# A change to a kernel

A Trainium2 kernel in raw Bass. Each change is traced through the code before it is run; then its result is given, and at the end why.

## The inputs

The reference program's inputs, by name, type and shape:

~~~text
x: float32 [16, 64, 256]
ctx_768: float32 [16, 1024, 192]
L0_xattn_Wq: float32 [256, 256]
L0_xattn_bq: float32 [256]
L0_xattn_Wk: float32 [256, 192]
L0_xattn_bk: float32 [256]
L0_xattn_Wv: float32 [256, 192]
L0_xattn_bv: float32 [256]
L0_attn_w_qkv: float32 [256, 768]
L0_attn_ln_w: float32 [256]
L0_attn_w_proj: float32 [256, 256]
L0_ffn_gate_w: float32 [8, 256]
L0_ffn_w1: float32 [8, 256, 704]
L0_ffn_w2: float32 [8, 704, 256]
L0_ffn_w3: float32 [8, 256, 704]
L0_ffn_sw1: float32 [256, 384]
L0_ffn_sw2: float32 [384, 256]
L0_ffn_sw3: float32 [256, 384]
L1_xattn_Wq: float32 [256, 256]
L1_xattn_bq: float32 [256]
L1_xattn_Wkv: float32 [512, 192]
L1_xattn_bkv: float32 [512]
L1_xattn_Wo: float32 [256, 256]
L1_xattn_bo: float32 [256]
L1_attn_attention_mask: int32 [4, 512]
L1_attn_ln_attn_g: float32 [256]
L1_attn_ln_attn_b: float32 [256]
L1_attn_Wq: float32 [256, 256]
L1_attn_bq: float32 [256]
L1_attn_Wk: float32 [256, 256]
L1_attn_bk: float32 [256]
L1_attn_Wv: float32 [256, 256]
L1_attn_bv: float32 [256]
L1_attn_ln_conv_g: float32 [256]
L1_attn_ln_conv_b: float32 [256]
L1_attn_conv_w: float32 [256, 64, 4]
L1_attn_conv_b: float32 [256]
L1_attn_ln_boom_g: float32 [256]
L1_attn_ln_boom_b: float32 [256]
L1_attn_Wb: float32 [1024, 256]
L1_attn_bb: float32 [1024]
L1_attn_Wu: float32 [256, 1024]
L1_attn_bu: float32 [256]
L1_ffn_router_W: float32 [256, 8]
L1_ffn_router_b: float32 [8]
L1_ffn_W1: float32 [8, 256, 1024]
L1_ffn_b1: float32 [8, 1024]
L1_ffn_W2: float32 [8, 1024, 256]
L1_ffn_b2: float32 [8, 256]
L2_xattn_Wq: float32 [256, 512]
L2_xattn_Wk: float32 [192, 512]
L2_xattn_Wv: float32 [192, 512]
L2_xattn_Wo: float32 [512, 256]
L2_xattn_bo: float32 [256]
L2_attn_theta_log: float32 [128]
L2_attn_nu_log: float32 [128]
L2_attn_gamma_log: float32 [128]
L2_attn_B_re: float32 [128, 256]
L2_attn_B_im: float32 [128, 256]
L2_attn_C_re: float32 [256, 128]
L2_attn_C_im: float32 [256, 128]
L2_attn_D: float32 [256]
L2_ffn_Wg: float32 [256, 8]
L2_ffn_bg: float32 [8]
L2_ffn_W1: float32 [8, 256, 1024]
L2_ffn_W2: float32 [8, 256, 1024]
L2_ffn_W3: float32 [8, 1024, 256]
L3_xattn_Wq: float32 [256, 512]
L3_xattn_Wk: float32 [192, 512]
L3_xattn_Wv: float32 [192, 512]
L3_xattn_Wo: float32 [512, 256]
L3_xattn_bo: float32 [256]
L3_attn_in_proj_w: float32 [256, 1024]
L3_attn_conv_w: float32 [512, 1, 3]
L3_attn_conv_b: float32 [512]
L3_attn_x_proj_w: float32 [512, 544]
L3_attn_dt_proj_w: float32 [512, 512]
L3_attn_dt_proj_b: float32 [512]
L3_attn_out_proj_w: float32 [512, 256]
L3_attn_A_log: float32 [512, 16]
L3_attn_D_param: float32 [512]
L3_ffn_k0: bool [512, 1024]
L3_ffn_k1: bool [1024, 1024]
L3_ffn_k2: bool [1024, 256]
L3_ffn_s0: float32 []
L3_ffn_s1: float32 []
L3_ffn_s2: float32 []
~~~

## The kernel

This version passes the check below. Parts that the changes do not touch are left out, as marked.

~~~python
import concourse.bass as bass
from concourse import mybir
from contextlib import ExitStack
F32 = mybir.dt.float32
BF16 = mybir.dt.bfloat16
U8 = mybir.dt.uint8
I32 = mybir.dt.int32
ALU = mybir.AluOpType
ACT = mybir.ActivationFunctionType
AX = mybir.AxisListType
P = 128
B, S, D = 16, 64, 256
T = B * S
NT = T // P
DC = D // P
# ... lines 16 to 18 left out
HALF = 512
class Chip:
    SEMS = 24
    def __init__(self, nc):
        self.nc = nc
        self.sets = [[nc.alloc_semaphore(f"stage_{s}_{n}") for n in range(self.SEMS)] for s in range(2)]
        self.stages = self.names = 0
        self.folded = nc.alloc_semaphore("residual_folded")
        self.abs_ready = nc.alloc_semaphore("abs_ready")
        self.rows_cleared = nc.alloc_semaphore("rows_cleared")
# ... lines 29 to 34 stand in the diff
        self.mine = list(chip.sets[chip.stages % 2])
        self.other = chip.sets[(chip.stages + 1) % 2]
        self.first = chip.stages == 0
        chip.stages += 1
        self.stack = ExitStack()
# ... lines 40 to 44 left out
    def sbuf(self, *shape, dtype=F32):
        self.chip.names = n = self.chip.names + 1
        return self.stack.enter_context(self.nc.sbuf_tensor(f"buf{n}", list(shape), dtype))
    def psum(self, *shape):
        self.chip.names = n = self.chip.names + 1
        return self.stack.enter_context(self.nc.psum_tensor(f"acc{n}", list(shape), F32))
    def sems(self, n):
        return [self.mine.pop() for _ in range(n)]
# ... lines 53 to 61 left out
def begin(chip, X, xn, xnT, ident, loads, sets=()):
    layer_norm(chip, X, xnT, ident, keep=xn, sets=sets, loads=loads)
class Chain:
    def __init__(self, eng, sem, base=0):
        self.eng, self.sem, self.base, self.n = eng, sem, base, 0
    def link(self, ins):
        self.n += 1
        ins.then_inc(self.sem, 1)
        self.eng.wait_ge(self.sem, self.base + self.n)
def layer_norm(chip, src, dstT, ident, eps=1e-5, keep=None, gain=None, sets=(), loads=()):
    nc = chip.nc
    with Stage(chip) as st:
# ... lines 74 to 77 left out
        xn = keep if keep is not None else st.sbuf(P, NT, D)
        turned = [[st.psum(P, HALF) for h in range(2)] for c in range(DC)]
# ... lines 80 to 82 left out
        block = st.block()
# ... lines 84 to 152 left out
def matmul_jobs(chip, jobs, loads, setup=None, nbanks=6, then=None):
    nc = chip.nc
    with Stage(chip) as st:
        banks = [st.psum(P, HALF) for _ in range(nbanks)]
        loaded, prepared, filled, act_done, dve_done, steps, act_steps, pool_steps = st.sems(8)
        done = {"act": act_done, "dve": dve_done, "steps": steps, "act_steps": act_steps, "pool_steps": pool_steps}
        then = then or {}
        turn, counts = [], {"act": 0, "dve": 0}
        for _, _, on, _ in jobs:
            counts[on] += 1
            turn.append(counts[on])
        block = st.block()
        @block.sync
        def _(sync):
            st.clear_other_set(sync)
            for dst, src in loads[0::2]:
                sync.dma_start(dst, src).then_inc(loaded, 16)
        @block.tensor
        def _(pe):
# ... lines 172 to 175 left out
            for n, (pairs, (r, w), on, write) in enumerate(jobs):
                if n >= nbanks:
                    before = jobs[n - nbanks][2]
# ... lines 179 to 212 left out
            def _(pool):
                then["pool"](pool, done)
def rows(r):
    return r if isinstance(r, slice) else slice(0, r)
def copy_out(dst):
    def write(eng, acc):
        return eng.copy(dst, acc) if is_scalar_engine(eng) else eng.tensor_copy(dst, acc)
    return write
def is_scalar_engine(eng):
    return eng.engine == mybir.EngineType.Activation
def halves(h):
    return slice(h * HALF, (h + 1) * HALF)
def lru(chip, X, xn, xnT, ident, w):
    nc = chip.nc
    HID = 128
    with ExitStack() as es:
        def sb(*shape):
            chip.names = n = chip.names + 1
            return es.enter_context(nc.sbuf_tensor(f"lru{n}", list(shape), F32))
# ... lines 232 to 248 left out
            def _(sync):
                st.clear_other_set(sync)
# ... lines 251 to 288 left out
        jobs = []
        for dst, wt in ((re[0], Bre), (im[0], Bim)):
            for h in range(2):
                def write(eng, acc, dst=dst, h=h):
                    return eng.activation(dst[:, halves(h)], acc, ACT.Copy, scale=g[:, 0:1])
# ... lines 294 to 299 left out
            def _(sync):
                st.clear_other_set(sync)
# ... lines 302 to 319 left out
        jobs = []
        for j in range(NT):
            def write(eng, acc, j=j):
                return eng.tensor_tensor(X[:, j, :], X[:, j, :], acc, ALU.add)
# ... lines 324 to 329 left out
        block = st.block()
        @block.vector
        def _(dve):
            for dst, value in sets:
                dve.memset(dst, value).then_inc(cleared, 1)
            dve.wait_ge(cleared, len(sets))
# ... lines 336 to 346 left out
        turned, written = st.sems(2)
        block = st.block()
        @block.sync
        def _(sync):
            st.clear_other_set(sync)
# ... lines 352 to 361 left out
        def _(dve):
            for j in range(NT):
                dve.wait_ge(turned, j + 1)
                write(dve, j, banks[j % 4][:, 0:D]).then_inc(written, 1)
def buffers(chip, es):
    def sb(*shape, dtype=F32):
        chip.names = n = chip.names + 1
        return es.enter_context(chip.nc.sbuf_tensor(f"buf{n}", list(shape), dtype))
    return sb
def tile(j):
    return slice(j * P, (j + 1) * P)
def binary_mlp(chip, X, xn, xnT, ident, w):
    F = 1024
    FC = F // P
    with ExitStack() as es:
        sb = buffers(chip, es)
        W0, W1, W2 = sb(P, DC, F), sb(P, FC, F), sb(P, FC, D)
# ... lines 379 to 390 left out
                def _(sync):
                    st.clear_other_set(sync)
                @block.scalar
                def _(act):
                    act.activation(W2[:, :, :], k2[:, :, :], ACT.Copy, scale=2.0, bias=-1.0)
                    act.activation(W1[:, 0:4, :], k1[:, 0:4, :], ACT.Copy, scale=2.0, bias=-1.0)
# ... lines 397 to 404 left out
            def write(eng, acc):
                if is_scalar_engine(eng):
                    return eng.activation(dst, acc, ACT.Relu, scale=sc[:, n:n + 1])
                return eng.tensor_scalar(dst, acc, sc[:, n:n + 1], 0.0, ALU.mult, ALU.max)
            return write
        jobs = []
        for n, (wt, src, kc, dst) in enumerate(((W0, xnT, DC, h1), (W1, h1, FC, h2))):
# ... lines 412 to 418 left out
            def write(eng, acc, j=j):
                return eng.scalar_tensor_tensor(out=X[:, j, :], in0=acc, scalar=sc[:, 2:3], in1=X[:, j, :],
                                                op0=ALU.mult, op1=ALU.add)
# ... lines 422 to 424 left out
    K, F = 4, 1024
# ... lines 426 to 428 left out
        sb = buffers(chip, es)
        H = sb(P, NT, D)
        aT = sb(P, DC, T)
        ones = sb(1, P)
# ... lines 433 to 452 left out
                    def write(eng, acc, c=c, h=h):
                        return eng.activation(convT[:, c, halves(h)], acc, ACT.Identity, bias=cb[:, c:c + 1])
# ... lines 455 to 459 left out
        layer_norm(chip, H, aT, ident, gain=(w["ln_attn_g"], w["ln_attn_b"]))
# ... lines 461 to 468 left out
                        def write(eng, acc, dst=dst, n=n, m=m, h=h):
                            b = bqkv[:, n, m:m + 1]
                            if is_scalar_engine(eng):
                                return eng.activation(dst[:, m, halves(h)], acc, ACT.Identity, bias=b)
                            return eng.tensor_scalar(dst[:, m, halves(h)], acc, b, None, ALU.add)
# ... lines 474 to 480 left out
                def _(sync):
                    st.clear_other_set(sync)
# ... lines 483 to 499 left out
        layer_norm(chip, H, aT, ident, gain=(w["ln_boom_g"], w["ln_boom_b"]))
        g = sb(P, FC, T)
        jobs = []
        for h in range(2):
            for m in range(FC):
                def write(eng, acc, m=m, h=h):
                    return eng.activation(g[:, m, halves(h)], acc, ACT.Gelu, bias=bb[:, m:m + 1])
                jobs.append(([(Wb[:, c, tile(m)], aT[:, c, halves(h)]) for c in range(DC)], (P, HALF), "act", write))
        matmul_jobs(chip, jobs, [])
        jobs = []
        for j in range(NT):
            def write(eng, acc, j=j):
                eng.tensor_tensor(X[:, j, :], X[:, j, :], H[:, j, :], ALU.add).then_inc(chip.folded, 1)
                eng.wait_ge(chip.folded, j + 1)
                return eng.tensor_tensor(X[:, j, :], X[:, j, :], acc, ALU.add)
# ... lines 515 to 517 left out
E = 8
def peeled(eng, n, first=1, last=0):
    yield from range(first)
    if n - last > first:
        with eng.Fori(first, n - last) as i:
            yield i
    yield from range(n - last, n)
def later(step, least):
    return step >= least if isinstance(step, int) else True
# ... lines 527 to 529 left out
        sb = buffers(chip, es)
# ... lines 531 to 533 left out
        ones = sb(1, P)
        begin(chip, X, xn, xnT, ident, loads + [(lower[:, :], w["lower"].partition_broadcast(P))],
              [(ones[:, :], 1.0)])
        jobs = []
        for j in range(NT):
            def write(eng, acc, j=j):
                return eng.tensor_copy(logits[:, j, :], acc)
# ... lines 541 to 549 left out
            def _(sync):
                st.clear_other_set(sync)
            @block.scalar
            def _(act):
                act.wait_ge(shifted, 1)
                act.activation(ex[:, :, :], ex[:, :, :], ACT.Exp).then_inc(exp_done, 1)
# ... lines 556 to 580 left out
TILES = 26
def routing_tables(sb, w):
    tables = {"tri": sb(P, P), "lower": sb(P, E * E), "tile_rows": sb(P, TILES), "tile_no": sb(P, TILES)}
    return tables, [(t[:, :], w[n] if n == "tri" else w[n].partition_broadcast(P)) for n, t in tables.items()]
def routed_experts(chip, X, xn, xnT, ident, choice, chosen, K, tables, width, gated, loads_of, shared=None):
    nc = chip.nc
    bias = not gated
    M = -(-width // P)
    last = width - (M - 1) * P
    UP = 2 if gated else 1
    RING = 4
    with ExitStack() as es:
        sb = buffers(chip, es)
        pos, picked = sb(P, NT, E), sb(P, NT, E)
        before = sb(P, NT + 1, E)
        count, tiles, base, grid = sb(P, E), sb(P, E), sb(P, E), sb(P, TILES * E)
        tri, lower, tile_rows, tile_no = (tables[n] for n in ("tri", "lower", "tile_rows", "tile_no"))
        ones, tile_expert = sb(P, P), sb(P, TILES)
        expert_int, rounds_int = sb(1, TILES, dtype=I32), sb(1, 1, dtype=I32)
        row, scale = sb(P, K, NT), sb(P, K, NT)
# ... lines 601 to 606 left out
        flat = "p j e -> p (j e)"
        jobs = [([(ones[:, :], before[:, NT, :])], (P, E), "dve", copy_out(count[:, :])),
                ([(tri[:, :], chosen[:, :, :].rearrange(flat)), (ones[:, :], before[:, 0:NT, :].rearrange(flat))],
                 (P, NT * E), "dve", copy_out(pos[:, :, :].rearrange(flat)))]
        matmul_jobs(chip, jobs, [], setup=prefixes)
# ... lines 612 to 615 left out
            def _(sync):
                st.clear_other_set(sync)
# ... lines 618 to 652 left out
        with Stage(chip) as st:
# ... lines 654 to 671 left out
            if shared:
                s1, s3, s2, hid_s = shared
                MS = s2.shape[1]
# ... lines 675 to 702 left out
                def tokens(n, x):
                    wait_past(sync, turned, n - 1)
                    sync.dma_start(rows_in[x][:, :], chip.sent[bass.ds(n, 1)].rearrange("o p d -> (o p) d")
                                   ).then_inc(row_in[x], 16)
# ... lines 707 to 776 left out
            def _(act):
                def take_out(n, x):
                    act.wait_ge(turned, n + 1)
                    wait_past(act, up_filled, (n - 1) * M)
                    act.copy(taken[x][:, :, :], acc_turn[:, :, :]).then_inc(taken_ready, 1)
# ... lines 782 to 817 left out
            def _(dve):
# ... lines 819 to 864 left out
                for j in range(NT):
                    if j % 2 == 0:
                        dve.wait_ge(gathered[j // 2], got + 32 * K)
                    for k in range(K):
                        if k:
                            dve.wait_ge(weighed, (3 if K == 2 else 1) + j + 1)
                        dve.scalar_tensor_tensor(out=X[:, j, :], in0=back[:, j, k, :], scalar=scale[:, k, j:j + 1],
                                                 in1=X[:, j, :], op0=ALU.mult, op1=ALU.add
                                                 ).then_inc(weighed if k == 0 else hid_ready, 1)
def shared_and_routed(chip, X, xn, xnT, ident, w):
    HID, SH = 704, 384
    with ExitStack() as es:
        sb = buffers(chip, es)
        choice, chosen, gate = sb(P, NT, E), sb(P, NT, E), sb(P, DC, E)
        MS = SH // P
# ... lines 880 to 892 left out
        routed_experts(chip, X, xn, xnT, ident, choice, chosen, 2, tables, HID, True, loads_of, (s1, s3, s2, hid_s))
def top1_experts(chip, X, xn, xnT, ident, w):
    with ExitStack() as es:
        sb = buffers(chip, es)
        choice, chosen, gate, gb = sb(P, NT, E), sb(P, NT, E), sb(P, DC, E), sb(1, E)
        tables, table_loads = routing_tables(sb, w)
        route(chip, X, xn, xnT, ident, gate, gb, 1, "all", w, choice, chosen,
              [(gate[:, :, :], w["router_W"]), (gb[:, :], w["router_b"])] + table_loads)
        def loads_of(x, e, Wup, Wdn, b_up, b_dn):
            one = bass.ds(e, 1)
            return ([(Wup[x][0][:, :, :], w["W1"][one].rearrange("o p k n -> p (o k) n"))],
                    [(b_up[x][:, :], w["b1"][one].rearrange("o p m -> p (o m)")),
                     (Wdn[x][:, :, :], w["W2"][one].rearrange("o p k n -> p (o k) n")),
# ... lines 906 to 1065 stand in the diff
    R = HT * S
    N = heads // HT
    BL = 2 if N > 1 else 4
    U = BL * N
    PAIR = 2 * N
    ROUNDS, G = B // BL, B * N
    K1 = q1.shape[0]
    NB = 2 if N > 1 else 4
    with Stage(chip) as st:
# ... lines 1075 to 1086 left out
        acc_m0, acc_m1, acc_y = acc_my[:, 0:R], acc_my[0:C1, R:2 * R], acc_my[:, D:2 * D]
        ctx_in = st.sems(NB)
        (ones_ready, staged, scores_ready, max_ready, probs_ready, probs_turned, turned_copied, mixed_filled,
         inverse_ready, mixed_ready, mixed_turned, mixed_copied, y_filled, added) = st.sems(14)
        block = st.block()
# ... lines 1092 to 1181 left out
        def _(act):
            def body(i, u, g):
# ... lines 1184 to 1191 left out
                if live(g, 3):
                    v = (u - 3) % U
                    h0, at = v % N * HT, (v // N) % 2 * S
# ... lines 1195 to 1203 left out
        def _(dve):
# ... lines 1205 to 1207 left out
            def body(i, u, g):
# ... lines 1209 to 1217 left out
                if live(g, 4) and (u - 4) % PAIR == PAIR - 1:
                    p = i * (U // PAIR) + (u - 3 - PAIR) // PAIR
                    at = bass.ds(p, 1)
# ... lines 1221 to 1236 left out
        sb = buffers(chip, es)
        qT, q0, q1 = sb(P, DC, T), sb(P, 1, T), sb(C1 + 1, 1, T)
        Wq, Wk, bq = sb(P, DC, D), sb(P, DC, CC + 1), sb(P, DC)
        out0, out1, bv, ones = sb(P, 1, D), sb(C1, 1, D), sb(1, D), sb(1, P)
# ... lines 1241 to 1243 left out
        jobs = []
        for m in range(DC):
            for h in range(2):
                def write(eng, acc, m=m, h=h):
                    return eng.tensor_scalar(qT[:, m, halves(h)], acc, bq[:, m:m + 1], D ** -0.5, ALU.add, ALU.mult)
                jobs.append(([(Wq[:, k, tile(m)], xnT[:, k, halves(h)]) for k in range(DC)], (P, HALF), "dve", write))
        matmul_jobs(chip, jobs, [])
        jobs = []
# ... lines 1252 to 1272 left out
        acc_y = st.psum(P, HALF)
# ... lines 1274 to 1276 left out
        block = st.block()
# ... lines 1278 to 1292 left out
        def _(pool):
            pool.tensor_tensor(X[:, :, :], X[:, :, :], bias[:, :].unsqueeze(1).broadcast_to([P, NT, D]), ALU.add
                               ).then_inc(biased, 1)
# ... lines 1296 to 1399 left out
            def add(g):
                if g == 0:
                    dve.wait_ge(biased, 1)
                dve.wait_ge(y_filled, g + 1)
                dve.tensor_tensor(X[:, g, :], X[:, g, :], acc_y[:, 0:L], ALU.add).then_inc(added, 1)
# ... lines 1405 to 1416 left out
def eight_head_xattn(chip, X, xn, xnT, ident, w):
    HEADS, DH = 8, 64
# ... lines 1419 to 1421 left out
        sb = buffers(chip, es)
# ... lines 1423 to 1434 left out
                    def write(eng, acc, m=m, h=h):
                        dst = qT[:, m, halves(h)]
                        if is_scalar_engine(eng):
                            return eng.activation(dst, acc, ACT.Copy, scale=DH ** -0.5)
                        return eng.tensor_scalar(dst, acc, DH ** -0.5, None, ALU.mult)
# ... lines 1440 to 1448 left out
                            def write(eng, acc, qd=qd, n=2 * i + e, h=h):
                                dst = qd[:, 8 * h:8 * h + 8, n, :]
                                src = acc.rearrange("p (b s) -> p b s", s=S)
                                return eng.copy(dst, src) if is_scalar_engine(eng) else eng.tensor_copy(dst, src)
# ... lines 1453 to 1471 left out
    RING = 8
    K1 = C1 + 1
    with ExitStack() as es:
        sb = buffers(chip, es)
# ... lines 1476 to 1483 left out
        jobs = []
# ... lines 1485 to 1679 left out
                def add(g):
                    if g == 0:
                        dve.wait_ge(biased, 1)
                    dve.wait_ge(y_filled, g + 1)
                    dve.tensor_tensor(X[:, g, :], X[:, g, :], acc_y, ALU.add).then_inc(added, 1)
# ... lines 1685 to 1703 left out
def selective_scan(chip, X, xn, xnT, ident, w):
    nc = chip.nc
    CH, NS = 512, 16
    C = CH // P
    with ExitStack() as es:
        sb = buffers(chip, es)
# ... lines 1710 to 1712 left out
        early = es.enter_context(ExitStack())
# ... lines 1714 to 1726 left out
                    def write(eng, acc, m=m, h=h):
                        if m < C:
                            return eng.tensor_copy(up[:, m, 8 * h:8 * h + 8, 1:S + 1],
                                                   acc.rearrange("p (b s) -> p b s", s=S))
                        return eng.activation(gate[:, m - C, halves(h)], acc, ACT.Silu)
# ... lines 1732 to 1803 left out
        with Stage(chip) as st:
# ... lines 1805 to 1878 left out
            def _(pe):
                for i, x, s, c, n in rounds(pe):
                    pe.wait_ge(out_ready, n + 1)
                    first = isinstance(s, int) and s == 0
                    last = isinstance(s, int) and s == NS - 1
# ... lines 1884 to 1886 left out
        jobs = []
        for j in range(NT):
            def write(eng, acc, j=j):
                return eng.tensor_tensor(X[:, j, :], X[:, j, :], acc, ALU.add)
            jobs.append(([(u[:, k, tile(j)], Wo[:, k, :]) for k in range(C)], (P, D), "dve", write))
        matmul_jobs(chip, jobs, [])
def turn_to_features(chip, pairs, ident):
    with Stage(chip) as st:
        banks = [st.psum(P, HALF) for _ in range(6)]
        turned, act_done, dve_done = st.sems(3)
        block = st.block()
        units = [(src, dst, c, h) for src, dst in pairs for c in range(DC) for h in range(2)]
        @block.sync
        def _(sync):
            st.clear_other_set(sync)
# ... lines 1902 to 1910 left out
        def _(act):
            for n, (src, dst, c, h) in enumerate(units):
                if n % 2 == 0:
                    act.wait_ge(turned, n + 1)
                    act.copy(dst[:, c, halves(h)], banks[n % 6][:, :]).then_inc(act_done, 1)
        @block.vector
        def _(dve):
            for n, (src, dst, c, h) in enumerate(units):
                if n % 2 == 1:
                    dve.wait_ge(turned, n + 1)
                    dve.tensor_copy(dst[:, c, halves(h)], banks[n % 6][:, :]).then_inc(dve_done, 1)
def local_attention(chip, X, xn, xnT, ident, w):
    nc = chip.nc
    DH = 16
    N = D // DH // 2
    BL = 2
    ROUNDS = B // BL
    with ExitStack() as es:
        sb = buffers(chip, es)
# ... lines 1930 to 1932 left out
        with ExitStack() as inner:
# ... lines 1934 to 1965 left out
            def root(act, done):
                act.wait_ge(done["steps"], 6)
                act.activation(std[:, :, :], ms[:, :, :], ACT.Sqrt).then_inc(done["act_steps"], 1)
            matmul_jobs(chip, jobs, [], then={"dve": normalise, "act": root})
            turn_to_features(chip, ((qk[0], qT), (qk[1], kT)), ident)
        with Stage(chip) as st:
# ... lines 1972 to 1977 left out
            scale, scaled = st.sbuf(P, D), st.sbuf(P, D)
# ... lines 1979 to 1981 left out
            acc_o, acc_y = st.psum(P, HALF), st.psum(P, HALF)
            acc_mixed, acc_scale = acc_o[:, 0:D], acc_o[:, D:2 * D]
            (always, staged, scored, shifted, exp_done, turned, turned_copied, mixed_filled, mixed_ready,
             values_ready, spread_ready, scale_ready, scaled_ready, y_filled, added, score_steps, norm_steps
             ) = st.sems(17)
            block = st.block()
            def steps(eng, body):
                for i in peeled(eng, ROUNDS, 3):
# ... lines 1990 to 1994 left out
                return lag <= g < B + lag if isinstance(g, int) else True
            @block.sync
            def _(sync):
                st.clear_other_set(sync)
                for scratch in (chip.sent_rows, chip.done_rows):
# ... lines 2000 to 2005 stand in the diff
                    if live(g, 0):
                        if later(g, 2):
                            pool.wait_ge(scored, g - 1)
                        for c in range(DC):
                            for s in range(2):
                                q = N // DC
                                pool.tensor_tensor(
                                    a[x][:, c * q:(c + 1) * q, s, :],
                                    qT[:, c:c + 1, bass.ds(g * S, S)].broadcast_to([P, q, S]),
                                    pairs_mask[:, :, s:s + 1].broadcast_to([P, q, S]), ALU.mult).then_inc(staged, 1)
                    if live(g, 1):
                        if later(g, 3):
                            pool.wait_ge(mixed_filled, g - 2)
                        pool.tensor_copy(values[(x + 1) % 2][:, :], v[:, bass.ds(g - 1, 1), :].rearrange(
# ... lines 2020 to 2079 left out
            def _(dve):
                dve.memset(total[0][:, :], 0.0).then_inc(always, 1)
                def body(i, x, g):
# ... lines 2083 to 2106 left out
                    if live(g, 2):
                        y = x % 2
                        dve.wait_ge(mixed_filled, g - 1)
                        dve.tensor_copy(scale[:, :], acc_scale).then_inc(scale_ready, 1)
                        dve.wait_ge(scale_ready, g - 1)
                        dve.tensor_tensor(scaled[:, :], acc_mixed, scale[:, :], ALU.mult).then_inc(scaled_ready, 1)
                        dve.wait_ge(scaled_ready, g - 1)
                        if y == 0 and later(g, 4):
                            dve.wait_ge(y_filled, i - 1)
# ... lines 2116 to 2118 left out
                        if y == 1:
                            at = bass.ds(i - 1, 1)
                            dve.wait_ge(y_filled, i)
                            dve.tensor_tensor(X[:, at, :].rearrange("p o d -> p (o d)"),
                                              X[:, at, :].rearrange("p o d -> p (o d)"), acc_y[:, 0:D], ALU.add
                                              ).then_inc(added, 1)
                steps(dve, body)
def program(nc, w, out, stages):
    chip = Chip(nc)
    with ExitStack() as es:
        X = es.enter_context(nc.sbuf_tensor("x_tokens", [P, NT, D], F32))
        xn = es.enter_context(nc.sbuf_tensor("xn_tokens", [P, NT, D], F32))
        xnT = es.enter_context(nc.sbuf_tensor("xn_features", [P, DC, T], F32))
        ident = es.enter_context(nc.sbuf_tensor("identity", [P, P], F32))
# ... lines 2133 to 2138 stand in the diff
            block = st.block()
            @block.vector
            def _(dve):
                dve.memset(zeros[:, :], 0.0).then_inc(zeroed, 1)
            @block.sync
            def _(sync):
                st.clear_other_set(sync)
                sync.dma_start(X[:, :, :], w["x"]).then_inc(loaded, 16)
                sync.dma_start(ident[:, :], w["identity"]).then_inc(loaded, 16)
                sync.wait_ge(zeroed, 1)
                sync.wait_ge(loaded, 32)
# ... lines 2150 to 2152 left out
        for s in stages:
            LAYERS[s](chip, X, xn, xnT, ident, sub(s + "_"))
        with Stage(chip) as st:
            stored = nc.alloc_semaphore("x_stored")
            block = st.block()
            @block.sync
            def _(sync):
                st.clear_other_set(sync)
                sync.dma_start(out, X[:, :, :]).then_inc(stored, 16)
                sync.wait_ge(stored, 16)
LAYERS = {"L0_attn": local_attention, "L3_attn": selective_scan, "L1_xattn": sixteen_head_xattn, "L0_xattn": one_head_xattn, "L2_xattn": eight_head_xattn, "L3_xattn": eight_head_xattn, "L0_ffn": shared_and_routed, "L1_ffn": top1_experts, "L2_ffn": capacity_experts, "L2_attn": lru, "L3_ffn": binary_mlp, "L1_attn": conv_pool_mlp}
STAGES = ["L0_xattn", "L0_attn", "L0_ffn", "L1_xattn", "L1_attn", "L1_ffn", "L2_xattn", "L2_attn", "L2_ffn", "L3_xattn", "L3_attn", "L3_ffn"]
def layouts(inputs):
# ... lines 2166 to 2231 left out
    def per_expert(m):
        return m.reshape(E, -1, P, m.shape[-1]).transpose(0, 2, 1, 3)
# ... lines 2234 to 2237 left out
    whole = a[p + "w2"].shape[1] // P * P
# ... lines 2239 to 2243 left out
    o[p + "W1"], o[p + "W2"] = per_expert(a[p + "W1"]), per_expert(a[p + "W2"])
    o[p + "b1"] = a[p + "b1"].reshape(E, -1, P).transpose(0, 2, 1)
    o[p + "b2"] = a[p + "b2"]
    p = "L2_ffn_"
    o[p + "Wg"], o[p + "bg"] = kpn(a[p + "Wg"]), a[p + "bg"].reshape(1, E)
# ... lines 2249 to 2255 stand in the diff
        o[q + "tile_no"] = np.arange(TILES, dtype=np.float32)
    return o
def kernel(**inputs):
    import numpy as np
    import concourse.bacc as bacc
# ... lines 2261 to 2263 left out
    for name, a in layouts(inputs).items():
        a = np.ascontiguousarray(a)
        arrays[f"in_{name}"] = a
        w[name] = nc.dram_tensor(f"in_{name}", a.shape, mybir.dt.from_np(a.dtype), kind="ExternalInput").ap()
    out = nc.dram_tensor("out_0", (P, NT, D), F32, kind="ExternalOutput").ap()
    program(nc, w, out, STAGES)
    r = run(nc, [arrays], core_ids=[0])
    got = np.asarray(r.results[0]["out_0"])
    return got.transpose(1, 0, 2).reshape(B, S, D)
~~~

## The check

Each version is built for the chip and then run in the instruction-level simulator with its race detector on. The run must end, and the outputs must be finite and agree with the reference within bounds. A version can fail by a data race, a semaphore race, a deadlock, NaN or inf, wrong values, a read of memory that it has not written, or a refusal by the build. The simulator fills memory that was never written with NaN and refuses most reads of bytes that still belong to an earlier tile. The race detector takes semaphore waits and drains, with what follows from them, as order. Queue order serves between TensorE's matmuls and transposes, except in the row-tile case below; on another engine it does not order a compute instruction's write after an earlier compute instruction's read, whatever the distance. It also counts as data races, when nothing orders them, two engines on one PSUM bank and 32-partition quadrant, reads included; two matmuls from different row tiles of one tiling mode into one bank and quadrant; and two Pool instructions in which different Q7 cores both read or both write the same 16 partitions, the cores being counted from each operand's start partition. A wait on an engine's compute instruction covers its earlier compute instructions. Most reads of SBUF or PSUM bytes last written under another tensor's name are refused, padding included.

## Change 1, to the kernel above

~~~diff
--- before.py
+++ after.py
@@ -29,6 +29,9 @@
         self.scattered = nc.alloc_semaphore("rows_scattered")
         self.gathered = [nc.alloc_semaphore(f"rows_gathered_{n}") for n in range(4)]
         self.moved = 0
+        self.slots_cleared = nc.alloc_semaphore("slots_cleared")
+        self.slots_scattered = nc.alloc_semaphore("slots_scattered")
+        self.slots_gathered = [nc.alloc_semaphore(f"slots_gathered_{n}") for n in range(4)]
 class Stage:
     def __init__(self, chip):
         self.chip, self.nc = chip, chip.nc
@@ -906,160 +909,224 @@
                      (b_dn[x][:, :], w["b2"][one].rearrange("o d -> (o d)").partition_broadcast(P))])
         routed_experts(chip, X, xn, xnT, ident, choice, chosen, 1, tables, 1024, False, loads_of)
 def capacity_experts(chip, X, xn, xnT, ident, w):
+    nc = chip.nc
     HID = 1024
     M = HID // P
     CAP = int(T / E * 1.25)
     HC = CAP // 2
+    SLOTS = E * CAP
+    K = 2
+    RING = 4
     with ExitStack() as es:
         sb = buffers(chip, es)
         choice, chosen, gate, gb = sb(P, NT, E), sb(P, NT, E), sb(P, DC, E), sb(1, E)
-        slot, before = sb(P, NT, E), sb(P, NT, E)
-        tri, ones, iota = sb(P, P), sb(P, P), sb(P, CAP)
+        slot, before, spill = sb(P, NT, E), sb(P, NT, E), sb(P, NT, E)
+        tri, ones, firsts = sb(P, P), sb(P, P), sb(P, 2 * E)
+        row, scale = sb(P, K, NT), sb(P, K, NT)
+        to_int, from_int = sb(P, K, NT, dtype=I32), sb(P, K, NT, dtype=I32)
         route(chip, X, xn, xnT, ident, gate, gb, 2, "chosen", w, choice, chosen,
               [(gate[:, :, :], w["Wg"]), (gb[:, :], w["bg"]), (tri[:, :], w["tri"]),
-               (iota[:, :], w["iota"].partition_broadcast(P))])
+               (firsts[:, :], w["firsts"].partition_broadcast(P))])
         def prefixes(dve, chain):
             dve.memset(ones[:, :], 1.0)
             chain.link(dve.memset(before[:, 0, :], 0.0))
             for j in range(1, NT):
                 chain.link(dve.tensor_tensor(before[:, j, :], before[:, j - 1, :], chosen[:, j - 1, :], ALU.add))
         flat = "p j e -> p (j e)"
-        def write(eng, acc):
-            return eng.tensor_tensor(slot[:, :, :].rearrange(flat), acc, chosen[:, :, :].rearrange(flat), ALU.mult)
+        def places(dve, done):
+            c = Chain(dve, done["pool_steps"])
+            c.link(dve.engine_nop())
+            dve.wait_ge(done["dve"], 1)
+            full = [P, NT, E]
+            c.link(dve.tensor_scalar(spill[:, :, :], slot[:, :, :], CAP + 0.5, None, ALU.is_gt))
+            c.link(dve.tensor_tensor(spill[:, :, :], spill[:, :, :],
+                                     firsts[:, E:2 * E].unsqueeze(1).broadcast_to(full), ALU.mult))
+            c.link(dve.tensor_tensor(slot[:, :, :], slot[:, :, :], spill[:, :, :], ALU.add))
+            c.link(dve.tensor_tensor(slot[:, :, :], slot[:, :, :],
+                                     firsts[:, 0:E].unsqueeze(1).broadcast_to(full), ALU.add))
+            c.link(dve.tensor_tensor(slot[:, :, :], slot[:, :, :], chosen[:, :, :], ALU.mult))
+            c.link(dve.tensor_reduce(row[:, 0, :], slot[:, :, :], AX.X, ALU.max))
+            c.link(dve.tensor_reduce(row[:, 1, :], slot[:, :, :], AX.X, ALU.add))
+            c.link(dve.tensor_tensor(row[:, 1, :], row[:, 1, :], row[:, 0, :], ALU.subtract))
+            c.link(dve.tensor_tensor(spill[:, :, :], slot[:, :, :], row[:, 0, :].unsqueeze(2).broadcast_to(full),
+                                     ALU.is_equal))
+            c.link(dve.tensor_scalar(row[:, :, :], row[:, :, :], -1.0, None, ALU.add))
+            dve.tensor_copy(to_int[:, :, :], row[:, :, :])
+            c.link(dve.tensor_scalar(row[:, :, :], row[:, :, :], float(SLOTS), None, ALU.min))
+            dve.tensor_copy(from_int[:, :, :], row[:, :, :])
         jobs = [([(tri[:, :], chosen[:, :, :].rearrange(flat)), (ones[:, :], before[:, :, :].rearrange(flat))],
-                 (P, NT * E), "dve", write)]
-        matmul_jobs(chip, jobs, [], setup=prefixes)
+                 (P, NT * E), "dve", copy_out(slot[:, :, :].rearrange(flat)))]
+        matmul_jobs(chip, jobs, [], setup=prefixes, then={"dve": places})
         with Stage(chip) as st:
             W1, W2 = ([st.sbuf(P, DC, HID) for _ in range(2)] for _ in range(2))
             W3 = [st.sbuf(P, M, D) for _ in range(2)]
-            cur, scale = ([st.sbuf(P, NT) for _ in range(2)] for _ in range(2))
-            hot = [st.sbuf(P, NT, CAP) for _ in range(2)]
-            hotT = st.sbuf(HC, 2, T)
-            taken = st.sbuf(P, DC, CAP)
-            sil, hid = st.sbuf(P, M, CAP), st.sbuf(P, M, CAP)
-            given = st.sbuf(HC, 2, D)
-            acc_take, acc_out = st.psum(P, DC, HALF // 2), st.psum(HC, 2, D)
-            acc_turn = [st.psum(P, HALF) for _ in range(2)]
-            acc_up = [st.psum(P, 2, HALF // 2) for _ in range(2)]
-            acc_y = [st.psum(P, HALF) for _ in range(2)]
-            weights_in = st.sems(2)
-            (cols_ready, cur_steps, hot_ready, take_filled, taken_ready, turned, turn_copied, up_filled, silu_done,
-             hid_ready, out_filled, given_ready, y_filled, added) = st.sems(14)
+            rows_in = [st.sbuf(HC, 2, D) for _ in range(2)]
+            taken = [st.sbuf(P, DC, CAP) for _ in range(2)]
+            sil, hid = st.sbuf(P, RING, CAP), st.sbuf(P, M, CAP)
+            out = st.sbuf(P, DC, CAP)
+            given = [st.sbuf(HC, 2, D) for _ in range(2)]
+            back = st.sbuf(P, NT, K, D)
+            acc_up = [st.psum(P, 2, HALF // 2) for _ in range(RING)]
+            acc_down = st.psum(P, DC, HALF // 2)
+            acc_turn = st.psum(P, DC, HALF // 2)
+            acc_back = st.psum(HC, 2, D)
+            up_in, down_in, row_in, written = st.sems(2), st.sems(2), st.sems(2), st.sems(2)
+            scattered, gathered = chip.slots_scattered, chip.slots_gathered
+            (turned, taken_ready, up_filled, silu_done, hid_ready, down_filled, out_ready, turned_back, given_ready,
+             weighed, added) = st.sems(11)
+            sent = chip.slots_sent[0:SLOTS].rearrange("(e s p) d -> e p s d", s=2, p=HC)
+            done = chip.slots_done[0:SLOTS].rearrange("(e s p) d -> e p s d", s=2, p=HC)
             block = st.block()
             @block.sync
             def _(sync):
                 st.clear_other_set(sync)
-                for i in peeled(sync, E // 2):
+                def weights(e):
+                    x = e % 2
+                    if e >= 2:
+                        sync.wait_ge(up_filled, (e - 1) * M)
+                    for dst, name in ((W1, "W1"), (W2, "W2")):
+                        sync.dma_start(dst[x][:, :, :], w[name][e]).then_inc(up_in[x], 16)
+                    if e >= 2:
+                        sync.wait_ge(down_filled, e - 1)
+                    sync.dma_start(W3[x][:, :, :], w["W3"][e]).then_inc(down_in[x], 16)
+                def tokens(e):
+                    if e >= 2:
+                        sync.wait_ge(turned, e - 1)
+                    sync.dma_start(rows_in[e % 2][:, :, :], sent[e]).then_inc(row_in[e % 2], 16)
+                for e in range(2):
+                    weights(e)
+                sync.wait_ge(scattered, 16 * K * NT)
+                for e in range(2):
+                    tokens(e)
+                for e in range(2, E):
+                    weights(e)
+                    tokens(e)
+            @block.gpsimd
+            def _(pool):
+                pool.wait_ge(chip.slots_cleared, 32)
+                for j in range(NT):
+                    for k in range(K):
+                        pool.indirect_dma_start(chip.slots_sent, bass.IndirectOffsetOnAxis(to_int[:, k, j:j + 1], axis=0),
+                                                xn[:, j, :], None).then_inc(scattered, 16)
+                for k in (1, 0):
+                    experts = E - k
                     for x in range(2):
-                        e = i * 2 + x
-                        if later(i, 1):
-                            sync.wait_ge(out_filled, e - 1)
-                        for dst, name in ((W1, "W1"), (W2, "W2"), (W3, "W3")):
-                            sync.dma_start(dst[x][:, :, :], w[name][bass.ds(e, 1)].rearrange("o p k n -> p (o k) n")
-                                           ).then_inc(weights_in[x], 16)
+                        pool.wait_ge(written[x], (experts + 1 - x) // 2 * 16)
+                    for j in range(NT):
+                        pool.indirect_dma_start(back[:, j, k, :], None, chip.slots_done,
+                                                bass.IndirectOffsetOnAxis(from_int[:, k, j:j + 1], axis=0)
+                                                ).then_inc(gathered[k * 2 + j // 4], 16)
             @block.tensor
             def _(pe):
-                for i in peeled(pe, E // 2):
-                    for x in range(2):
-                        e = i * 2 + x
-                        pe.wait_ge(hot_ready, e + 1)
-                        if later(e, 1):
-                            pe.wait_ge(taken_ready, e)
+                def take(e):
+                    x = e % 2
+                    pe.wait_ge(row_in[x], e // 2 * 16 + 16)
+                    if e:
+                        pe.wait_ge(taken_ready, e)
+                    for c in range(DC):
+                        for s in range(2):
+                            ins = pe.transpose(acc_turn[:, c, s * HC:(s + 1) * HC], rows_in[x][:, s, tile(c)],
+                                               ident[0:HC, 0:HC])
+                    ins.then_inc(turned, 1)
+                def give(e):
+                    pe.wait_ge(out_ready, e + 1)
+                    if e:
+                        pe.wait_ge(given_ready, e)
+                    for s in range(2):
                         for c in range(DC):
-                            for j in range(NT):
-                                ins = pe.matmul(acc_take[:, c, 0:CAP], xn[:, j, tile(c)], hot[x][:, j, :],
-                                                start=(j == 0), stop=(j == NT - 1))
-                        ins.then_inc(take_filled, 1)
-                        for n in range(4):
-                            if later(e * 4 + n, 2):
-                                pe.wait_ge(turn_copied, e * 4 + n - 1)
-                            for q in range(4):
-                                s, j = n // 2, (n % 2) * 4 + q
-                                ins = pe.transpose(acc_turn[n % 2][0:HC, q * P:(q + 1) * P],
-                                                   hot[x][:, j, s * HC:(s + 1) * HC], ident[:, :])
-                            ins.then_inc(turned, 1)
-                        pe.wait_ge(weights_in[x], i * 48 + 48)
-                        pe.wait_ge(taken_ready, e + 1)
-                        for m in range(M):
-                            if later(e * M + m, 2):
-                                pe.wait_ge(hid_ready, e * M + m - 1)
-                            for u, wt in enumerate((W1[x], W2[x])):
-                                for k in range(DC):
-                                    ins = pe.matmul(acc_up[m % 2][:, u, 0:CAP], wt[:, k, tile(m)], taken[:, k, :],
-                                                    start=(k == 0), stop=(k == DC - 1))
-                            ins.then_inc(up_filled, 1)
-                        pe.wait_ge(hid_ready, e * M + M)
-                        if later(e, 1):
-                            pe.wait_ge(given_ready, e)
-                        for s in range(2):
-                            for k in range(M):
-                                ins = pe.matmul(acc_out[:, s, :], hid[:, k, s * HC:(s + 1) * HC], W3[x][:, k, :],
-                                                start=(k == 0), stop=(k == M - 1))
-                        ins.then_inc(out_filled, 1)
-                        pe.wait_ge(given_ready, e + 1)
-                        pe.wait_ge(turn_copied, e * 4 + 4)
-                        for j in range(NT):
-                            if later(e * NT + j, 2):
-                                pe.wait_ge(added, e * NT + j - 1)
-                            for s in range(2):
-                                ins = pe.matmul(acc_y[j % 2][:, 0:D], hotT[:, s, tile(j)], given[:, s, :],
-                                                start=(s == 0), stop=(s == 1))
-                            ins.then_inc(y_filled, 1)
+                            ins = pe.transpose(acc_back[:, s, tile(c)], out[:, c, s * HC:(s + 1) * HC], ident[:, :])
+                    ins.then_inc(turned_back, 1)
+                take(0)
+                for e in range(E):
+                    x = e % 2
+                    pe.wait_ge(up_in[x], e // 2 * 32 + 32)
+                    pe.wait_ge(taken_ready, e + 1)
+                    for m in range(M):
+                        n = e * M + m
+                        if n >= RING:
+                            pe.wait_ge(hid_ready, n - RING + 1)
+                        for u, wt in enumerate((W1[x], W2[x])):
+                            for k in range(DC):
+                                ins = pe.matmul(acc_up[n % RING][:, u, 0:CAP], wt[:, k, tile(m)], taken[x][:, k, :],
+                                                start=(k == 0), stop=(k == DC - 1))
+                        ins.then_inc(up_filled, 1)
+                        if e and m == 1:
+                            give(e - 1)
+                    if e + 1 < E:
+                        take(e + 1)
+                    pe.wait_ge(down_in[x], e // 2 * 16 + 16)
+                    if e:
+                        pe.wait_ge(out_ready, e)
+                    for c in range(DC):
+                        for k in range(M):
+                            if c == 0:
+                                pe.wait_ge(hid_ready, e * M + k + 1)
+                            ins = pe.matmul(acc_down[:, c, 0:CAP], W3[x][:, k, tile(c)], hid[:, k, :],
+                                            start=(k == 0), stop=(k == M - 1))
+                    ins.then_inc(down_filled, 1)
+                give(E - 1)
             @block.scalar
             def _(act):
-                for i in peeled(act, E // 2):
-                    for x in range(2):
-                        e = i * 2 + x
-                        act.wait_ge(take_filled, e + 1)
-                        if later(e, 1):
-                            act.wait_ge(up_filled, e * M)
-                        act.copy(taken[:, :, :], acc_take[:, :, 0:CAP]).then_inc(taken_ready, 1)
-                        for n in range(4):
-                            act.wait_ge(turned, e * 4 + n + 1)
-                            if n == 0 and later(e, 1):
-                                act.wait_ge(y_filled, e * NT)
-                            act.copy(hotT[:, n // 2, halves(n % 2)], acc_turn[n % 2][0:HC, :]).then_inc(turn_copied, 1)
-                        for m in range(M):
-                            act.wait_ge(up_filled, e * M + m + 1)
-                            if m == 0 and later(e, 1):
-                                act.wait_ge(hid_ready, e * M)
-                            act.activation(sil[:, m, :], acc_up[m % 2][:, 0, 0:CAP], ACT.Silu).then_inc(silu_done, 1)
-                        act.wait_ge(out_filled, e + 1)
-                        if later(e, 1):
-                            act.wait_ge(y_filled, e * NT)
-                        act.copy(given[:, :, :], acc_out[:, :, :]).then_inc(given_ready, 1)
+                def take_out(e):
+                    act.wait_ge(turned, e + 1)
+                    if e >= 2:
+                        act.wait_ge(up_filled, (e - 1) * M)
+                    act.copy(taken[e % 2][:, :, :], acc_turn[:, :, 0:CAP]).then_inc(taken_ready, 1)
+                def put_out(e):
+                    act.wait_ge(given_ready, e + 1)
+                    act.dma_start(done[e], given[e % 2][:, :, :]).then_inc(written[e % 2], 16)
+                take_out(0)
+                for e in range(E):
+                    for m in range(M):
+                        n = e * M + m
+                        act.wait_ge(up_filled, n + 1)
+                        if n >= RING:
+                            act.wait_ge(hid_ready, n - RING + 1)
+                        act.activation(sil[:, n % RING, :], acc_up[n % RING][:, 0, 0:CAP], ACT.Silu).then_inc(silu_done, 1)
+                        if e and m == 4:
+                            put_out(e - 1)
+                    if e + 1 < E:
+                        take_out(e + 1)
+                    act.wait_ge(down_filled, e + 1)
+                    if e:
+                        act.wait_ge(turned_back, e)
+                    act.copy(out[:, :, :], acc_down[:, :, 0:CAP]).then_inc(out_ready, 1)
+                put_out(E - 1)
             @block.vector
             def _(dve):
-                def one_hot(e, x):
-                    at = bass.ds(e, 1)
-                    if later(e, 2):
-                        dve.wait_ge(added, e * NT - NT)
-                    dve.tensor_copy(cur[x][:, :], slot[:, :, at].rearrange("p j o -> p (j o)"))
-                    dve.tensor_copy(scale[x][:, :], choice[:, :, at].rearrange("p j o -> p (j o)")
-                                    ).then_inc(cols_ready, 1)
-                    dve.wait_ge(cols_ready, e + 1)
-                    if later(e, 2):
-                        dve.wait_ge(turned, e * 4 - 4)
+                def give_out(e):
+                    dve.wait_ge(turned_back, e + 1)
+                    if e >= 2:
+                        dve.wait_ge(written[e % 2], e // 2 * 16)
+                    dve.tensor_copy(given[e % 2][:, :, :], acc_back[:, :, :]).then_inc(given_ready, 1)
+                def add(k):
                     for j in range(NT):
-                        ins = dve.tensor_scalar(hot[x][:, j, :], iota[:, :], cur[x][:, j:j + 1], None, ALU.is_equal)
-                    ins.then_inc(hot_ready, 1)
-                for i in peeled(dve, E // 2):
-                    for x in range(2):
-                        e = i * 2 + x
-                        one_hot(e, x)
-                        for m in range(M):
-                            dve.wait_ge(silu_done, e * M + m + 1)
-                            if m == 0 and later(e, 1):
-                                dve.wait_ge(out_filled, e)
-                            dve.tensor_tensor(hid[:, m, :], sil[:, m, :], acc_up[m % 2][:, 1, 0:CAP],
-                                              ALU.mult).then_inc(hid_ready, 1)
-                        if later(e, 1):
-                            dve.wait_ge(added, e * NT)
-                        for j in range(NT):
-                            dve.wait_ge(y_filled, e * NT + j + 1)
-                            dve.scalar_tensor_tensor(out=X[:, j, :], in0=acc_y[j % 2][:, 0:D],
-                                                     scalar=scale[x][:, j:j + 1], in1=X[:, j, :],
-                                                     op0=ALU.mult, op1=ALU.add).then_inc(added, 1)
+                        if j % 4 == 0:
+                            dve.wait_ge(gathered[k * 2 + j // 4], 64)
+                        if k == 0:
+                            dve.wait_ge(added, j + 1)
+                        dve.scalar_tensor_tensor(out=X[:, j, :], in0=back[:, j, k, :], scalar=scale[:, k, j:j + 1],
+                                                 in1=X[:, j, :], op0=ALU.mult, op1=ALU.add).then_inc(added, 1)
+                dve.tensor_tensor(spill[:, :, :], spill[:, :, :], choice[:, :, :], ALU.mult).then_inc(weighed, 1)
+                dve.wait_ge(weighed, 1)
+                dve.tensor_reduce(scale[:, 0, :], spill[:, :, :], AX.X, ALU.add)
+                dve.tensor_tensor(before[:, :, :], choice[:, :, :], spill[:, :, :], ALU.subtract).then_inc(weighed, 1)
+                dve.wait_ge(weighed, 2)
+                dve.tensor_reduce(scale[:, 1, :], before[:, :, :], AX.X, ALU.add).then_inc(weighed, 1)
+                dve.wait_ge(weighed, 3)
+                for e in range(E):
+                    if e:
+                        dve.wait_ge(down_filled, e)
+                    for m in range(M):
+                        n = e * M + m
+                        dve.wait_ge(silu_done, n + 1)
+                        dve.tensor_tensor(hid[:, m, :], sil[:, n % RING, :], acc_up[n % RING][:, 1, 0:CAP], ALU.mult
+                                          ).then_inc(hid_ready, 1)
+                        if e and m == 3:
+                            give_out(e - 1)
+                give_out(E - 1)
+                for k in (1, 0):
+                    add(k)
 def attend_context(chip, X, q0, q1, out0, out1, out_bias, ones, w, heads, ident):
     nc = chip.nc
     HT = min(heads, 2)
@@ -2000,6 +2067,11 @@
                     sync.dma_start(scratch.rearrange("(n p) d -> p n d", p=P),
                                    chip.zeros[:, :].unsqueeze(1).broadcast_to([P, TILES, D])
                                    ).then_inc(chip.rows_cleared, 16)
+                slots = chip.slots_done.shape[0] - 1
+                sync.dma_start(chip.slots_sent[0:slots].rearrange("(n p) d -> p n d", p=P),
+                               chip.zeros[:, :].unsqueeze(1).broadcast_to([P, slots // P, D])
+                               ).then_inc(chip.slots_cleared, 16)
+                sync.dma_start(chip.slots_done[slots:slots + 1], chip.zeros[0:1, :]).then_inc(chip.slots_cleared, 16)
             @block.gpsimd
             def _(pool):
                 def body(i, x, g):
@@ -2133,6 +2205,9 @@
         zeros = chip.zeros = es.enter_context(nc.sbuf_tensor("zeros", [P, D], F32))
         chip.sent_rows = nc.dram_tensor("rows_sent", [TILES * P, D], F32, kind="Internal").ap()
         chip.done_rows = nc.dram_tensor("rows_done", [TILES * P, D], F32, kind="Internal").ap()
+        slots = E * int(T / E * 1.25)
+        chip.slots_sent = nc.dram_tensor("slots_sent", [slots + E * T, D], F32, kind="Internal").ap()
+        chip.slots_done = nc.dram_tensor("slots_done", [slots + 1, D], F32, kind="Internal").ap()
         chip.sent, chip.done = (r.rearrange("(n p) d -> n p d", p=P) for r in (chip.sent_rows, chip.done_rows))
         with Stage(chip) as st:
             loaded, zeroed = st.sems(2)
@@ -2249,7 +2324,8 @@
     for n in ("W1", "W2", "W3"):
         o[p + n] = per_expert(a[p + n])
     o[p + "tri"] = np.triu(np.ones((P, P), np.float32))
-    o[p + "iota"] = np.arange(1, int(T / E * 1.25) + 1, dtype=np.float32)
+    cap, e = int(T / E * 1.25), np.arange(E, dtype=np.float32)
+    o[p + "firsts"] = np.concatenate([cap * e, E * cap + (T - cap) * e])
     for q in ("L0_ffn_", "L1_ffn_"):
         o[q + "tri"] = o[p + "tri"]
         o[q + "tile_rows"] = P * np.arange(TILES, dtype=np.float32)
~~~

### Trace

1. Hunks in order.
 - `Chip`: six new semaphores, `slots_cleared`, `slots_scattered` and four `slots_gathered`.
 - `capacity_experts`: the one-hot dispatch is removed. `places` on VectorE computes DRAM rows in `slot`, `spill`, `row`, `to_int`, `from_int`. The new Stage scatters `xn` rows to `slots_sent`, runs the experts and gathers `slots_done` into `back`.
 - `local_attention`: two clearing DMAs.
 - `program`: the two DRAM tensors.
 - `layouts`: `iota` becomes `firsts`.

2. Sizes. T=1024, E=8, so CAP=160, HC=80, SLOTS=1280. `slots_sent` has 1280+8192=9472 rows and `slots_done` has 1281. The clear writes 1280 rows as 10 groups of 128, and row 1280 of `slots_done` is zeroed. `pool.wait_ge(chip.slots_cleared, 32)` needs both DMAs complete, and nothing else increments it.

3. Can a scatter leave the tensor or repeat a row? A kept entry gets e*160+slot-1, at most 1279. A spilled one gets 1280+1024e+slot-1, at most 1280+7168+1023=9471. Blocks are disjoint, so rows are unique and in bounds. Gather rows are capped by `ALU.min` at 1280, the zeroed row.

4. PSUM and semaphores. `acc_up` takes 4 banks, `acc_down`, `acc_turn` and `acc_back` one each (2*256*4 = 2048 bytes): 7 of 8. `st.sems` gives 8+11=19 of 24. The Stage's SBUF is roughly 82 KiB per partition, near that of the code removed. Nothing here refuses.

5. The up ring. PE job n writes bank n%4 after `hid_ready` >= n-3, hence after the DVE product of job n-4, which itself waited for `silu_done` n-3. For n=4 the wait is 1; for n=63 it is 60. ACT writes `sil` slot n%4 under the same wait. Bank and slot are closed.

6. The other buffers at e=0, 3, 7.
 - `acc_turn`: take(3) waits `taken_ready` 3.
 - `taken[1]`: take_out(3) waits `up_filled` 16, experts 0 and 1 finished.
 - `hid`: DVE at e=3 waits `down_filled` 3.
 - `acc_down`: PE waits `out_ready` 3; `out`: ACT waits `turned_back` 3.
 - `given[1]`: give_out(7) waits `written[1]` 48, so put_out(7) cannot fill in for an earlier DMA's count.
 - `acc_back`: give(7) waits `given_ready` 7.
 All are ordered.

7. Deadlock? At expert e, PE issues up 0 and 1, then give(e-1), which needs `out_ready` e; ACT copies that before any silu of e. DVE reaches give_out(e-1) after m=3 and ACT reaches put_out(e-1) after m=4; neither is needed by ups 0 to 4. tokens(2) follows weights(2), which needs `down_filled` 1; PE meets take(2) in e=1 before down(1), with down(0) already issued. tokens(3) needs `down_filled` 2, and take(3) sits in e=2. No cycle.

8. Early gather. For k=1, `experts = E - k` is 7, giving `written[0]` 64 and `written[1]` 48: experts 0 to 6 only. Is `row[:, 1, :]` never in expert 7? It is sum minus max, the smaller row. With both choices kept, the smaller belongs to e<=6. But a token whose expert 3 entry spilled has a row at least 1280, so a kept expert 7 entry, rows 1120 to 1279, becomes the smaller. There are 2048 choices for 1280 places, so spills are certain and this pairing is likely unless expert 7 fills first. That gather reads rows put_out(7) has not written and nothing orders. A fault depending on the data.

9. `places` on VectorE, neighbours taken one by one. Each `c.link` increments and waits, so `spill`, `slot` and both halves of `row` are ordered through the `-1.0` step. Then stand:
 `dve.tensor_copy(to_int[:, :, :], row[:, :, :])`
 `c.link(dve.tensor_scalar(row[:, :, :], row[:, :, :], float(SLOTS), None, ALU.min))`
 Is the copy's read of `row` ordered before the in-place write of `row`? The copy carries no increment, and no wait lies between it and the `tensor_scalar`. The previous link's wait precedes the copy. The link after the `tensor_scalar` comes too late: it covers both instructions only for later ones.

10. Could queue order serve? The check says that on an engine other than TensorE queue order does not order a write after an earlier read, whatever the distance. The Trainium skill's Vector page describes a DRAIN between DVE operations but warns that it is no data-visibility fence, and says an instruction that is not held starts earlier. No semaphore wait or explicit drain lies between the two printed instructions. Both touch the same 16 values on each of 128 partitions, so this is an unordered write after read, on every schedule and for every input.

11. Remaining VectorE pairs. `from_int` reads `row` last, and nothing writes `row` again. `tensor_reduce(scale[:, 0, :], spill...)` is followed by a second read of `spill`, harmless. `before` is written after the matmul of the previous Stage; the barrier lines of Stage are left out. `add(0)` waits `added` j+1 before rewriting `X[:, j, :]`, and each `gathered` wait of 64 counts four DMAs. These close.

12. Weighing. Two faults stand. The copy of `row` against its in-place minimum is certain and comes before the expert Stage. The k=1 gather against expert 7's write is data-dependent and later; it would be a race or a read of unwritten rows. The earlier, certain one decides, so a data race is expected.

Verdict before the run: it fails with a data race (chance of passing: 5 in 100).

### Result

The version produced NaN or inf.

~~~text
NonfiniteError: slots_done has 3840 nan elements, 11.71875% of the runs that the gather moves
~~~

## Trying a fix

Step 8 found this fault: 3840 elements are 15 rows of D=256, and 15 of 128 is the printed 11.71875% of one gather. Both `written` semaphores must reach 64 before either `k` reads `slots_done`. Step 9's unlinked copy into `to_int` needs a link too.

~~~diff
--- before.py
+++ after.py
@@ -952,5 +952,5 @@
                                      ALU.is_equal))
             c.link(dve.tensor_scalar(row[:, :, :], row[:, :, :], -1.0, None, ALU.add))
-            dve.tensor_copy(to_int[:, :, :], row[:, :, :])
+            c.link(dve.tensor_copy(to_int[:, :, :], row[:, :, :]))
             c.link(dve.tensor_scalar(row[:, :, :], row[:, :, :], float(SLOTS), None, ALU.min))
             dve.tensor_copy(from_int[:, :, :], row[:, :, :])
@@ -1009,8 +1009,7 @@
                         pool.indirect_dma_start(chip.slots_sent, bass.IndirectOffsetOnAxis(to_int[:, k, j:j + 1], axis=0),
                                                 xn[:, j, :], None).then_inc(scattered, 16)
+                for x in range(2):
+                    pool.wait_ge(written[x], E // 2 * 16)
                 for k in (1, 0):
-                    experts = E - k
-                    for x in range(2):
-                        pool.wait_ge(written[x], (experts + 1 - x) // 2 * 16)
                     for j in range(NT):
                         pool.indirect_dma_start(back[:, j, k, :], None, chip.slots_done,
~~~

Four stores per parity give 64 on each `written` semaphore, so every expert row has landed before the first gather, and row 1280 was zeroed earlier. No store waits on the gathers, so no cycle arises. The added link orders the read of `row` before its minimum, and `Chain` counts it itself. No memory or semaphore is added. The remaining risk is a fault that the NaN hid, in the scatter, the weights or a left-out line. Chance of passing: 88 in 100.

The patched version passed the check.

The pass shows that the check finds no fault on its inputs, with expert 7's rows awaited; the patched version was not run on a chip. The `k = 1` gather reads those rows, so the wait cures the fault and gives up the overlap with expert 7. "Both `written` semaphores must reach 64" is too strong: an index that kept expert 7 out of `k = 1` would also serve. The link was not tested alone.

## Why change 1 failed

A gather must be ordered after every store whose rows its index names; the Trainium skill's DMA page gives the store's completion semaphore as that order. Before the change no DRAM rows were involved: each expert's product reached `X` under `y_filled`. On a chip nothing would order this gather after expert 7's store, so it could fetch leftover bytes (not run).

The trace in hindsight. Step 8 reached the real cause and rightly called it data-dependent and likely, but step 12 ranked it second. That ranking was the mistake. With 2048 choices for 1280 places at least 768 spill, though this count does not fix which experts fill first. Step 12 also left the outcome between a race and a read of unwritten rows. The gather waits for experts 0 to 6 alone, and the check fills unwritten memory with NaN, so NaN belonged among the forecast outcomes.

Steps 9 and 10 blamed `dve.tensor_copy(to_int[:, :, :], row[:, :, :])` before the in-place `ALU.min`. By the check's stated rule that write after read is unordered, and the patched version wraps the copy in `c.link`. The message shows no race. Step 12 assumed, unchecked, that an earlier place in the program is reported first. Both places were patched in one try.

To carry over. When a gather is started before the last producer has written, check that its index column excludes that producer for every input, spilled entries included; ordering by row number is not ordering by expert once spilled entries get large rows.
